# A change to a kernel

A Trainium2 kernel in Tile. Each change is traced through the code before it is run; then its result is given, and at the end why.

## The inputs

From the reference program:

~~~python
kernel_name = 'mk_gps_d1_gnn_r8_e2eb9b'
~~~

The reference program's inputs, by name, type and shape:

~~~text
x: float32 [6250, 256]
src: int32 [106250]
dst: int32 [106250]
edge_attr_64: float32 [106250, 64]
L0_gnn_u: float32 [64, 128]
L0_gnn_W1: float32 [448, 512]
L0_gnn_b1: float32 [512]
L0_gnn_W2: float32 [512, 256]
L0_gnn_b2: float32 [256]
L0_mix_Wq: float32 [4, 256, 256]
L0_mix_Wk: float32 [4, 256, 256]
L0_mix_Wv: float32 [4, 256, 256]
L0_mix_Wo: float32 [4, 256, 256]
L0_mix_bo: float32 [4, 256]
L0_mix_ln1_g: float32 [4, 256]
L0_mix_ln1_b: float32 [4, 256]
L0_mix_W1: float32 [4, 256, 1024]
L0_mix_b1: float32 [4, 1024]
L0_mix_W2: float32 [4, 1024, 256]
L0_mix_b2: float32 [4, 256]
L0_mix_ln2_g: float32 [4, 256]
L0_mix_ln2_b: float32 [4, 256]
L0_ffn_router_w: float32 [32, 256]
L0_ffn_router_b: float32 [32]
L0_ffn_W1: float32 [32, 256, 64]
L0_ffn_b1: float32 [32, 64]
L0_ffn_W2: float32 [32, 64, 256]
L0_ffn_b2: float32 [32, 256]
~~~

## The kernel

This version passes the check below. Parts that the changes do not touch are left out, as marked.

~~~python
from contextlib import ExitStack
import numpy as np
import concourse.bass as bass
import concourse.tile as tile
from concourse import mybir
from concourse._compat import with_exitstack
from concourse.masks import make_identity
F32 = mybir.dt.float32
I32 = mybir.dt.int32
U32 = mybir.dt.uint32
AF = mybir.ActivationFunctionType
ALU = mybir.AluOpType
AX = mybir.AxisListType
PSUM = bass.MemoryType.PSUM
DRAM = bass.MemoryType.DRAM
P = 128
N = 6250
D = 256
E = 106250
DE = 64
NT = (N + P - 1) // P
NG = (N + 511) // 512
HEADS, DH = 8, 32
DEPTH = 4
FF = 1024
NHB = FF // P
GH = 512
NX = 32
XH = 64
EPS = 1e-5
QK_SCALE = DH ** -0.25
ET = (E + P - 1) // P
EB = 4
NEB = (ET + EB - 1) // EB
CB = 2
NTAB = 4
# ... lines 37 to 50 stand in the diff
    const = ctx.enter_context(tc.tile_pool(name="const", bufs=1))
    psum = ctx.enter_context(tc.tile_pool(name="psum", bufs=6, space=PSUM))
    def bank(dtype=F32):
        return psum.tile([P, 512], dtype, name="mm")
    def bank2():
        return psum.tile([P, 2, 512], F32, name="seg", bufs=2)
    ident = const.tile([P, P], F32, name="ident")
    make_identity(nc, ident)
    eps = const.tile([P, 1], F32, name="eps")
# ... lines 60 to 70 stand in the diff
        r = min(P, N - i0 * P)
        return i0, n, r, i0 * P, min(512, N - i0 * P)
    def pairs(n):
        return [(j, min(2, n - j)) for j in range(0, n, 2)]
    def row_bcast(pool, i0, n, name):
        t = pool.tile([P, n], F32, name=name)
        nc.sync.dma_start(out=t, in_=rows[:, i0:i0 + n].to_broadcast([P, n]))
# ... lines 78 to 84 stand in the diff
        rs = small.tile([P, 4], F32, name="rs")
        for j in range(n):
            nc.vector.bn_stats(out=st[:r, j, :], in_=source(j))
# ... lines 88 to 93 stand in the diff
    def transposed(hT, z, n, r, cnt, gcol=None, bcol=None):
        for k in range(2):
            ps = bank()
            for j in range(n):
                nc.tensor.transpose(ps[:, j * P:j * P + r], z[j][:r, k * P:(k + 1) * P], ident[:r, :r])
            if gcol is None:
                nc.scalar.copy(hT[:, k, :cnt], ps[:, :cnt])
            else:
                nc.scalar.activation(hT[:, k, :cnt], ps[:, :cnt], AF.Identity,
                                     bias=col[:, bcol + k:bcol + k + 1], scale=col[:, gcol + k:gcol + k + 1])
    with ExitStack() as body:
        small = body.enter_context(tc.tile_pool(name="small", bufs=3))
        state = body.enter_context(tc.tile_pool(name="state", bufs=1))
        wff = body.enter_context(tc.tile_pool(name="wff", bufs=1))
        ffp = body.enter_context(tc.tile_pool(name="ffp", bufs=1))
        X = state.tile([P, NT, D], F32, name="X")
        qT = state.tile([P, 2, N], F32, name="qT")
        M = state.tile([P, 2, D], F32, name="M")
        FFW, BO, B2 = {}, {}, {}
        def load_w1(l):
            FFW["w1", l] = wff.tile([P, 2, FF], F32, name="w1")
            nc.sync.dma_start(out=FFW["w1", l], in_=w1[l].rearrange("(k p) f -> p k f", p=P))
        def load_w2(l):
            FFW["w2", l] = wff.tile([P, NHB, D], F32, name="w2")
            nc.sync.dma_start(out=FFW["w2", l], in_=w2[l].rearrange("(k p) c -> p k c", p=P))
            B2[l] = row_bcast(wff, (DEPTH + l) * D, D, "b2")
        def load_wo(l):
            FFW["wo", l] = wff.tile([P, 2, D], F32, name="wo")
            nc.sync.dma_start(out=FFW["wo", l], in_=wo[l].rearrange("(k p) c -> p k c", p=P))
        def load_bo(l):
            BO[l] = row_bcast(wff, l * D, D, "bo")
        Z2, HT2 = {}, {}
        def attn_out(l, g):
            i0, n, r, t0, cnt = group(g)
            for j0, m in pairs(n):
                ps = bank().rearrange("p (j d) -> p j d", j=2)
                for j in range(m):
                    c0 = t0 + (j0 + j) * P
                    for k in range(2):
                        nc.tensor.matmul(ps[:r, j, :], qT[:, k, c0:c0 + r], M[:, k, :], start=(k == 0), stop=(k == 1))
                xs = X[:r, i0 + j0:i0 + j0 + m, :]
                nc.vector.tensor_tensor(out=xs, in0=ps[:r, :m, :], in1=xs, op=ALU.add)
                nc.vector.tensor_tensor(out=xs, in0=xs, in1=BO[l][:r].unsqueeze(1).to_broadcast([r, m, D]), op=ALU.add)
            z = [ffp.tile([P, D], F32, name="z2", bufs=4) for _ in range(n)]
            layernorm(small, n, r, lambda j: X[:r, i0 + j, :], lambda j: z[j][:r])
            Z2[g] = z
        def attn_out_t(l, g):
            i0, n, r, t0, cnt = group(g)
            HT2[g] = ffp.tile([P, 2, 512], F32, name="hT2")
            transposed(HT2[g], Z2.pop(g), n, r, cnt, C_G2 + 2 * l, C_B2 + 2 * l)
        HID = {}
        def ff_in(l, g):
            i0, n, r, t0, cnt = group(g)
            h, w = HT2.pop(g), FFW["w1", l]
            HID[g] = []
            for b in range(NHB):
                ps = bank()
                for k in range(2):
                    nc.tensor.matmul(ps[:, :cnt], w[:, k, b * P:(b + 1) * P], h[:, k, :cnt], start=(k == 0), stop=(k == 1))
                hid = ffp.tile([P, 512], F32, name="hid", bufs=NHB)
                c = C_F1 + l * NHB + b
                nc.scalar.activation(hid[:, :cnt], ps[:, :cnt], AF.Gelu, bias=col[:, c:c + 1], scale=1.0)
                HID[g].append(hid)
        def ff_out(l, g):
            i0, n, r, t0, cnt = group(g)
            hid, w = HID.pop(g), FFW["w2", l]
            for j0, m in pairs(n):
                ps = bank().rearrange("p (j d) -> p j d", j=2)
                for j in range(m):
                    c0 = (j0 + j) * P
                    for b in range(NHB):
                        nc.tensor.matmul(ps[:r, j, :], hid[b][:, c0:c0 + r], w[:, b, :], start=(b == 0), stop=(b == NHB - 1))
                xs = X[:r, i0 + j0:i0 + j0 + m, :]
                nc.vector.tensor_tensor(out=xs, in0=ps[:r, :m, :], in1=xs, op=ALU.add)
                nc.vector.tensor_tensor(out=xs, in0=xs, in1=B2[l][:r].unsqueeze(1).to_broadcast([r, m, D]), op=ALU.add)
        with ExitStack() as mix:
            wqp = mix.enter_context(tc.tile_pool(name="wqp", bufs=1))
            ap = mix.enter_context(tc.tile_pool(name="ap", bufs=1))
            ep = mix.enter_context(tc.tile_pool(name="ep", bufs=2))
            for g in range(NG):
                i0, n, r, t0, cnt = group(g)
                nc.sync.dma_start(out=X[:r, i0:i0 + n, :], in_=node_rows(x, i0, n, r))
                if g == 0:
                    WQ = {}
                    def load_wqkv(l):
                        t = wqp.tile([P, 2, 3 * D], F32, name="wqkv")
                        for i, w in enumerate((wq, wv, wk)):
                            nc.sync.dma_start(out=t[:, :, i * D:(i + 1) * D], in_=w[l].rearrange("(k p) c -> p k c", p=P))
                        WQ[l] = t
                    load_wqkv(0)
            srci = ep.tile([P, ET], I32, name="srci", bufs=1)
            srcf = ep.tile([P, ET], F32, name="srcf", bufs=1)
            nc.sync.dma_start(out=srci, in_=src)
            nc.vector.tensor_copy(srcf, srci)
            dumpi = ep.tile([P, 1], I32, name="dumpi", bufs=1)
            dump = ep.tile([P, 1], F32, name="dump", bufs=1)
            nc.gpsimd.iota(dumpi, pattern=[[0, 1]], base=TDUMP, channel_multiplier=1)
            nc.vector.tensor_copy(dump, dumpi)
            earlier = ep.tile([P, P], F32, name="earlier", bufs=1)
            nc.gpsimd.memset(earlier, 1.0)
            nc.gpsimd.affine_select(out=earlier, in_=earlier, compare_op=ALU.is_gt, fill=0.0, base=0,
                                    pattern=[[-1, P]], channel_multiplier=1)
            zero = ep.tile([P, 10 * (DE + 1)], F32, name="zero", bufs=1)
            nc.vector.memset(zero, 0.0)
            for t in tabs:
# ... lines 199 to 205 stand in the diff
                b = steps["load"]
                if b >= NEB:
                    return
                t0 = b * EB
                m = min(CB * EB, ET - t0)
                t = ep.tile([P, CB * EB, DE + 1], F32, name="edge", bufs=3)
                nc.sync.dma_start(out=t[:, :m, :DE], in_=edge[:, t0:t0 + m, :])
                nc.vector.memset(t[:, :m, DE:], 1.0)
                for i in range(CB):
                    EDGE[b + i] = t[:, i * EB:(i + 1) * EB, :]
                steps["load"] = b + CB
            def edge_match():
# ... lines 218 to 225 left out
                for i in range(m):
                    nc.tensor.transpose(ps[:, i, :], srcf[:, t0 + i:t0 + i + 1].to_broadcast([P, P]), ident)
                eq = ep.tile([P, EB, P], F32, name="eq")
                nc.vector.tensor_tensor(out=eq[:, :m], in0=ps[:, :m], in1=idx.unsqueeze(2).to_broadcast([P, m, P]),
                                        op=ALU.is_equal)
                again = ep.tile([P, EB, P], F32, name="again", bufs=1)
                nc.vector.tensor_tensor(out=again[:, :m], in0=eq[:, :m], in1=earlier.unsqueeze(1).to_broadcast([P, m, P]),
                                        op=ALU.mult)
                a = ep.tile([P, EB], F32, name="a")
                nc.vector.tensor_reduce(out=a[:, :m], in_=again[:, :m], axis=AX.X, op=ALU.max)
                nc.vector.scalar_tensor_tensor(out=a[:, :m], in0=idx, scalar=dump, in1=a[:, :m],
                                               op0=ALU.subtract, op1=ALU.mult)
                row = ep.tile([P, EB], I32, name="row", bufs=4)
                nc.vector.tensor_tensor(out=row[:, :m], in0=idx, in1=a[:, :m], op=ALU.subtract)
                EQ[b] = (eq, row, m)
            def edge_add():
                b = steps["add"]
                if b >= steps["match"]:
                    return
                steps["add"] += 1
                eq, row, m = EQ.pop(b)
                e = EDGE.pop(b)
# ... lines 248 to 252 left out
                for i in range(m):
                    nc.gpsimd.indirect_dma_start(
                        out=tabs[i], out_offset=bass.IndirectOffsetOnAxis(ap=row[:, i:i + 1], axis=0),
                        in_=s[:, i, :], in_offset=None, compute_op=ALU.add)
# ... lines 257 to 265 left out
            def norm1(g):
                i0, n, r, t0, cnt = group(g)
                z = [ap.tile([P, D], F32, name="z1", bufs=4) for _ in range(n)]
                layernorm(small, n, r, lambda j: X[:r, i0 + j, :], lambda j: z[j][:r])
                Z1[g] = z
            def norm1_t(l, g):
                i0, n, r, t0, cnt = group(g)
                HT1[g] = ap.tile([P, 2, 512], F32, name="hT1")
                transposed(HT1[g], Z1.pop(g), n, r, cnt, C_G1 + 2 * l, C_B1 + 2 * l)
            def qkv(l, g):
                i0, n, r, t0, cnt = group(g)
                h, w = HT1.pop(g), WQ[l]
                kps = []
                gm = small.tile([P, 2], F32, name="gm")
                for b in range(2):
                    ps = bank()
                    for k in range(2):
                        c = 2 * D + b * P
                        nc.tensor.matmul(ps[:, :cnt], w[:, k, c:c + P], h[:, k, :cnt], start=(k == 0), stop=(k == 1))
                    nc.vector.tensor_reduce(out=gm[:, b:b + 1], in_=ps[:, :cnt], axis=AX.X, op=ALU.max)
                    kps.append(ps)
                alpha = None
                if g:
                    mx = small.tile([P, 2], F32, name="mx")
                    nc.vector.tensor_tensor(out=mx, in0=gm, in1=ctxt["m"], op=ALU.max)
                    alpha = small.tile([P, 2], F32, name="alpha")
                    nc.vector.tensor_tensor(out=alpha, in0=ctxt["m"], in1=mx, op=ALU.subtract)
                    nc.scalar.activation(alpha, alpha, AF.Exp, scale=QK_SCALE)
# ... lines 294 to 296 left out
                nb = small.tile([P, 2], F32, name="nb")
# ... lines 298 to 305 left out
                if g:
                    nc.vector.tensor_tensor(out=ctxt["l"], in0=ctxt["l"], in1=alpha, op=ALU.mult)
                    nc.vector.tensor_tensor(out=ctxt["l"], in0=ctxt["l"], in1=ks, op=ALU.add)
                else:
                    ctxt["l"] = small.tile([P, 2], F32, name="l", bufs=2)
                    nc.vector.tensor_copy(ctxt["l"], ks)
                qs, vs = [], []
                for j in range(n):
                    ps = bank()
                    for k in range(2):
                        nc.tensor.matmul(ps[:r], h[:, k, j * P:j * P + r], w[:, k, :2 * D], start=(k == 0), stop=(k == 1))
                    v = ap.tile([P, D], F32, name="v", bufs=4)
                    nc.scalar.copy(v[:r], ps[:r, D:])
                    q = ap.tile([P, HEADS, DH], F32, name="q", bufs=4)
                    qp = ps[:r, :D].rearrange("p (h d) -> p h d", h=HEADS)
                    qm = small.tile([P, HEADS], F32, name="qm")
                    nc.vector.tensor_reduce(out=qm[:r], in_=qp, axis=AX.X, op=ALU.max)
                    nc.vector.tensor_tensor(out=q[:r], in0=qp, in1=qm[:r].unsqueeze(2).to_broadcast([r, HEADS, DH]),
                                            op=ALU.subtract)
                    nc.scalar.activation(q[:r], q[:r], AF.Exp, scale=QK_SCALE)
                    qs.append(q)
                    vs.append(v)
                for j in range(n):
                    q = qs[j]
                    sm = small.tile([P, HEADS], F32, name="sm")
                    nc.vector.tensor_reduce(out=sm[:r], in_=q[:r], axis=AX.X, op=ALU.add)
                    nc.vector.reciprocal(sm[:r], sm[:r])
                    nc.vector.tensor_tensor(out=q[:r], in0=q[:r], in1=sm[:r].unsqueeze(2).to_broadcast([r, HEADS, DH]),
                                            op=ALU.mult)
                KVQ[g] = (ek, vs, qs, alpha)
            def context(g):
                i0, n, r, t0, cnt = group(g)
                ek, vs, qs, alpha = KVQ.pop(g)
                kt = []
                for b in range(2):
                    ps = bank()
                    for j in range(n):
                        nc.tensor.transpose(ps[:r, j * P:(j + 1) * P], ek[b][:, j * P:j * P + r], ident)
# ... lines 344 to 346 left out
                for k in range(2):
                    ps = bank()
                    for j in range(n):
                        q = qs[j].rearrange("p h d -> p (h d)")
                        nc.tensor.transpose(ps[:, j * P:j * P + r], q[:r, k * P:(k + 1) * P], ident[:r, :r])
                    nc.scalar.copy(qT[:, k, t0:t0 + cnt], ps[:, :cnt])
                ps = bank()[:, :D].rearrange("p (b c) -> p b c", b=2)
# ... lines 354 to 360 left out
                else:
                    for b in range(2):
                        nc.vector.scalar_tensor_tensor(out=ctxt["C"][:, b], in0=ctxt["C"][:, b], scalar=alpha[:, b:b + 1],
                                                       in1=ps[:, b], op0=ALU.mult, op1=ALU.add)
# ... lines 365 to 368 left out
            def context_out(l):
                rl = small.tile([P, 2], F32, name="rl")
                nc.vector.reciprocal(rl, ctxt["l"])
                C = ctxt["C"]
                ps = bank()
                for b in range(2):
                    nc.vector.scalar_tensor_tensor(out=C[:, b], in0=C[:, b], scalar=rl[:, b:b + 1], in1=heads,
                                                   op0=ALU.mult, op1=ALU.mult)
                    nc.tensor.transpose(ps[:, b * P:(b + 1) * P], C[:, b], ident)
                CT = ap.tile([P, 2, P], F32, name="CT")
                nc.vector.tensor_copy(CT, ps[:, :2 * P].rearrange("p (b c) -> p b c", b=2))
                ps = bank().rearrange("p (b c) -> p b c", b=2)
                for b in range(2):
                    nc.tensor.matmul(ps[:, b], CT[:, b], FFW["wo", l][:, b, :], start=True, stop=True)
                nc.vector.tensor_copy(M, ps)
            def start(g):
                i0, n, r, t0, cnt = group(g)
                layernorm(small, n, r, lambda j: X[:r, i0 + j, :], lambda j: X[:r, i0 + j, :])
# ... lines 387 to 389 left out
            load_bo(0)
            load_w1(0)
            load_w2(0)
            for g in range(NG):
                norm1_t(0, g)
                if g + 1 < NG:
                    start(g + 1)
                if g:
                    context(g - 1)
# ... lines 399 to 404 stand in the diff
                attn_out(l, 0)
                attn_out_t(l, 0)
                load_wo(l + 1)
                attn_out(l, 1)
                for g in range(NG):
                    ff_in(l, g)
                    edges()
                    if g + 1 < NG:
                        attn_out_t(l, g + 1)
# ... lines 414 to 431 left out
            while steps["add"] < NEB:
# ... lines 433 to 435 left out
        with ExitStack() as gs:
            gw = gs.enter_context(tc.tile_pool(name="gw", bufs=1))
            gp = gs.enter_context(tc.tile_pool(name="gp", bufs=1))
            gwx = gw.tile([P, 2, GH], F32, name="gwx")
            gwe = gw.tile([DE, GH], F32, name="gwe")
            gwu = gw.tile([P, GH], F32, name="gwu")
            gwo = gw.tile([P, GH // P, D], F32, name="gwo")
            nc.sync.dma_start(out=gwx, in_=gw1[0:D, :].rearrange("(k p) h -> p k h", p=P))
            nc.sync.dma_start(out=gwe, in_=gw1[D:D + DE, :])
            nc.sync.dma_start(out=gwu, in_=gw1[D + DE:, :])
            nc.sync.dma_start(out=gwo, in_=gw2.rearrange("(k p) c -> p k c", p=P))
            gb2 = row_bcast(gw, 2 * DEPTH * D, D, "gb2")
            rb = row_bcast(gw, (2 * DEPTH + 1) * D, NX, "rb")
            rw = gw.tile([P, 2, NX], F32, name="rw")
            nc.sync.dma_start(out=rw, in_=rwt.rearrange("(k p) e -> p k e", p=P))
            gb1 = gw.tile([P, GH // P], F32, name="gb1")
            ps = bank()
# ... lines 453 to 470 stand in the diff
                nc.sync.dma_start(out=xt[:r, :n, :], in_=node_rows(x, i0, n, r))
                tb = gp.tile([P, NTAB, 4, DE + 1], F32, name="tb")
                for i in range(NTAB):
                    nc.sync.dma_start(out=tb[:r, i, :n, :], in_=node_rows(tabs[i], i0, n, r))
                XT[g] = (xt, tb)
            def graph_in(g):
                i0, n, r, t0, cnt = group(g)
                xt, tb = XT[g]
                zx = [gp.tile([P, D], F32, name="zx", bufs=4) for _ in range(n)]
                layernorm(small, n, r, lambda j: xt[:r, j, :], lambda j: zx[j][:r])
                nc.vector.tensor_tensor(out=tb[:r, 0:2, :n], in0=tb[:r, 0:2, :n], in1=tb[:r, 2:4, :n], op=ALU.add)
                nc.vector.tensor_tensor(out=tb[:r, 0, :n], in0=tb[:r, 0, :n], in1=tb[:r, 1, :n], op=ALU.add)
                rc = small.tile([P, 4], F32, name="rc")
                nc.vector.tensor_scalar(out=rc[:r, :n], in0=tb[:r, 0, :n, DE], scalar1=1.0, scalar2=None, op0=ALU.max)
                nc.vector.reciprocal(rc[:r, :n], rc[:r, :n])
                ag = gp.tile([P, 4, DE], F32, name="ag")
                nc.vector.tensor_tensor(out=ag[:r, :n], in0=tb[:r, 0, :n, :DE],
                                        in1=rc[:r, :n].unsqueeze(2).to_broadcast([r, n, DE]), op=ALU.mult)
                ZX[g], AGG[g] = zx, ag
            def graph_hidden(g):
                i0, n, r, t0, cnt = group(g)
                xT = gp.tile([P, 2, 512], F32, name="xT")
                transposed(xT, ZX.pop(g), n, r, cnt)
                ag = AGG.pop(g)
                ps = bank()
                for j in range(n):
                    nc.tensor.transpose(ps[:DE, j * P:j * P + r], ag[:r, j, :], ident[:r, :r])
                aT = gp.tile([DE, 512], F32, name="aT")
                nc.vector.tensor_copy(aT[:, :cnt], ps[:DE, :cnt])
                GHID[g] = []
                for b in range(GH // P):
                    ps = bank()
                    for k in range(2):
                        nc.tensor.matmul(ps[:, :cnt], gwx[:, k, b * P:(b + 1) * P], xT[:, k, :cnt], start=(k == 0), stop=False)
                    nc.tensor.matmul(ps[:, :cnt], gwe[:, b * P:(b + 1) * P], aT[:, :cnt], start=False, stop=True)
                    h = gp.tile([P, 512], F32, name="gh", bufs=GH // P)
                    nc.scalar.activation(h[:, :cnt], ps[:, :cnt], AF.Relu, bias=gb1[:, b:b + 1], scale=1.0)
                    GHID[g].append(h)
            def graph_out(g):
# ... lines 510 to 515 stand in the diff
                        c0 = (j0 + j) * P
                        for b in range(GH // P):
                            nc.tensor.matmul(ps[:r, j, :], h[b][:, c0:c0 + r], gwo[:, b, :], start=(b == 0), stop=(b == GH // P - 1))
# ... lines 519 to 557 stand in the diff
            attn_out(l, 1)
            for g in range(NG):
                ff_in(l, g)
                graph_in(g)
                if g + 1 < NG:
                    attn_out_t(l, g + 1)
                if g:
                    graph_out(g - 1)
                if g + 1 < NG:
                    graph_load(g + 1)
                ff_out(l, g)
                if g + 2 < NG:
                    attn_out(l, g + 2)
                graph_hidden(g)
                if g:
# ... lines 573 to 690 stand in the diff
    edge = np.concatenate([edge, np.zeros((P * ET - E, DE), edge.dtype)]).reshape(P, ET, DE)
    def cols(a):
        return np.asarray(a).reshape(-1, P).T
    col = np.concatenate([cols(i[f"L0_mix_{n}"]) for n in ("ln1_g", "ln1_b", "ln2_g", "ln2_b", "b1")]
                         + [cols(i["L0_gnn_b1"]), cols(i["L0_gnn_u"][0])], axis=1)
    row = np.concatenate([np.asarray(i[n]).reshape(-1)
                          for n in ("L0_mix_bo", "L0_mix_b2", "L0_gnn_b2", "L0_ffn_router_b")])[None]
# ... lines 698 to 707 stand in the diff
    from concourse.bass_utils import run_bass_kernel_spmd
    nc = bacc.Bacc("TRN2", target_bir_lowering=False, num_devices=1)
    arrays, args = {}, []
    for name, a in _laid_out(inputs).items():
        a = np.ascontiguousarray(a)
        arrays[f"in_{name}"] = a
        args.append(nc.dram_tensor(f"in_{name}", a.shape, mybir.dt.from_np(a.dtype), kind="ExternalInput").ap())
    args.append(nc.dram_tensor("out_x", (N, D), F32, kind="ExternalOutput").ap())
    with tile.TileContext(nc) as tc:
        graph_layer_kernel(tc, *args)
    r = run_bass_kernel_spmd(nc, [arrays], core_ids=[0])
    return r.results[0]["out_x"]
~~~

## The check

Each version is built for the chip and then run in the instruction-level simulator with its race detector on. The run must end, and the outputs must be finite and agree with the reference within bounds. A version can fail by a data race, a semaphore race, a deadlock, NaN or inf, wrong values, a read of memory that it has not written, or a refusal by the build. The simulator fills memory that was never written with NaN and refuses most reads of bytes that still belong to an earlier tile. Tile gives a tile its slot at its first write; tiles of one tag take their slots in the order in which the code first writes them, while other ready work may be reordered; a deadlock over slots is found when the kernel is built. The race detector takes semaphore waits and drains, with what follows from them, as order. Queue order serves between TensorE's matmuls and transposes, except in the row-tile case below; on another engine it does not order a compute instruction's write after an earlier compute instruction's read, whatever the distance. It also counts as data races, when nothing orders them, two engines on one PSUM bank and 32-partition quadrant, reads included; two matmuls from different row tiles of one tiling mode into one bank and quadrant; and two Pool instructions in which different Q7 cores both read or both write the same 16 partitions, the cores being counted from each operand's start partition. A wait on an engine's compute instruction covers its earlier compute instructions. Most reads of SBUF or PSUM bytes last written under another tensor's name are refused, padding included.

## Change 1, to the kernel above

~~~diff
--- before.py
+++ after.py
@@ -37,14 +37,18 @@
 TROWS = 6400
 TDUMP = NT * P
 SLOTS = N // P + NX
-XROWS = NT * P
+XCAP = 50 * P
+XCLEAR = 8 * P
+NBIG = N // (XCLEAR + 1)
+XROW = D + 3
+XW = 2 * XH + D + 1
 C_G1, C_B1, C_G2, C_B2 = 0, 8, 16, 24
 C_F1 = 32
 C_GB = 64
 C_U = 68
 NCOL = 69
 @with_exitstack
-def graph_layer_kernel(ctx, tc, x, src, edge, cols, rows, rwt, gw1, gw2, wq, wk, wv, wo, w1, w2, xw1, xw2, out):
+def graph_layer_kernel(ctx, tc, x, src, edge, cols, rows, rwt, gw1, gw2, wq, wk, wv, wo, w1, w2, xw, out):
     nc = tc.nc
     ctx.enter_context(tc.manual_schedule())
     dram = ctx.enter_context(tc.tile_pool(name="dram", bufs=1, space=DRAM))
@@ -60,11 +64,14 @@
     nc.vector.memset(eps, EPS)
     col = const.tile([P, NCOL], F32, name="col")
     nc.sync.dma_start(out=col, in_=cols)
-    expert = const.tile([P, NT], F32, name="expert")
-    rank = const.tile([P, NT], F32, name="rank")
-    run = const.tile([P, NX], F32, name="run")
+    lanes = const.tile([P, P], F32, name="lanes")
+    nc.gpsimd.iota(lanes, pattern=[[1, P]], base=0, channel_multiplier=0, allow_small_or_imprecise_dtypes=True)
+    first = const.tile([P, NX], F32, name="first")
+    nc.gpsimd.iota(first, pattern=[[XCAP, NX]], base=0, channel_multiplier=0, allow_small_or_imprecise_dtypes=True)
+    free = const.tile([P, NX], F32, name="free")
+    spare = const.tile([1, 1], F32, name="spare")
     tabs = [dram.tile([TROWS, DE + 1], F32, name=f"tab{i}") for i in range(NTAB)]
-    x1d = dram.tile([XROWS, D], F32, name="x1d")
+    xtab = dram.tile([NX * XCAP, XROW], F32, name="xtab")
     def group(g):
         i0 = 4 * g
         n = min(4, NT - i0)
@@ -78,7 +85,7 @@
         return t
     def node_rows(t, i0, n, r):
         return t[i0 * P:i0 * P + (n - 1) * P + r, :].rearrange("(j p) d -> p j d", p=r)
-    def layernorm(small, n, r, source, dest):
+    def layernorm(small, n, r, source, dest, keep=None):
         st = small.tile([P, 4, 6], F32, name="st")
         mv = small.tile([P, 4, 2], F32, name="mv")
         sd = small.tile([P, 4], F32, name="sd")
@@ -88,6 +95,9 @@
             nc.vector.bn_aggr(out=mv[:r, j, :], in_=st[:r, j, :])
         nc.scalar.activation(sd[:r, :n], mv[:r, :n, 1], AF.Sqrt, bias=eps[:r], scale=1.0)
         nc.vector.reciprocal(rs[:r, :n], sd[:r, :n])
+        if keep is not None:
+            nc.vector.tensor_copy(keep[:r, :n, 0], mv[:r, :n, 0])
+            nc.vector.tensor_copy(keep[:r, :n, 1], rs[:r, :n])
         for j in range(n):
             nc.vector.tensor_scalar(out=dest(j), in0=source(j), scalar1=mv[:r, j, 0:1], scalar2=rs[:r, j:j + 1],
                                     op0=ALU.subtract, op1=ALU.mult)
@@ -199,7 +209,6 @@
                 tv = t.rearrange("(q p r) c -> q p (r c)", q=TROWS // (P * 10), p=P)
                 for q in range(TROWS // (P * 10)):
                     nc.sync.dma_start(out=tv[q], in_=zero)
-            nc.sync.dma_start(out=x1d[N:XROWS, :], in_=zero[:XROWS - N, :D])
             EDGE, EQ = {}, {}
             steps = {"load": 0, "match": 0, "add": 0}
             def edge_load():
@@ -399,6 +408,9 @@
                 qkv(0, g)
                 edges()
             context(NG - 1)
+            for e in range(NX):
+                nc.sync.dma_start(out=xtab[e * XCAP:e * XCAP + XCLEAR, :].rearrange("(p r) c -> p r c", p=P),
+                                  in_=zero[:, :XROW].unsqueeze(1).to_broadcast([P, XCLEAR // P, XROW]))
             for l in range(DEPTH - 1):
                 context_out(l)
                 load_wqkv(l + 1)
@@ -453,18 +465,18 @@
             for b in range(GH // P):
                 nc.tensor.matmul(ps[:, b:b + 1], gwu[:, b * P:(b + 1) * P], col[:, C_U:C_U + 1], start=True, stop=True)
             nc.vector.tensor_tensor(out=gb1, in0=ps[:, :GH // P], in1=col[:, C_GB:C_GB + GH // P], op=ALU.add)
-            experts = gw.tile([P, NX], F32, name="experts")
-            nc.gpsimd.iota(experts, pattern=[[1, NX]], base=0, channel_multiplier=0, allow_small_or_imprecise_dtypes=True)
             before = gw.tile([P, P], F32, name="before")
             nc.gpsimd.memset(before, 1.0)
             nc.gpsimd.affine_select(out=before, in_=before, compare_op=ALU.is_gt, fill=0.0, base=0,
                                     pattern=[[1, P]], channel_multiplier=-1)
             ones = gw.tile([P, P], F32, name="ones")
             nc.vector.memset(ones, 1.0)
-            nc.vector.memset(run, 0.0)
-            nc.vector.memset(rank, 0.0)
-            nc.vector.memset(expert, -1.0)
-            XT, ZX, AGG, GHID, Z3 = {}, {}, {}, {}, {}
+            nc.vector.tensor_copy(free, first)
+            down = gw.tile([P, NX], F32, name="down")
+            nc.vector.tensor_scalar(out=down, in0=lanes[:, :NX], scalar1=-1.0, scalar2=float(NX), op0=ALU.mult, op1=ALU.add)
+            number = gw.tile([P, NT], I32, name="number")
+            nc.gpsimd.iota(number, pattern=[[P, NT]], base=0, channel_multiplier=1)
+            XT, ZX, AGG, GHID, ROWS = {}, {}, {}, {}, {}
             def graph_load(g):
                 i0, n, r, t0, cnt = group(g)
                 xt = gp.tile([P, 4, D], F32, name="xt", bufs=2)
@@ -510,6 +522,7 @@
                 i0, n, r, t0, cnt = group(g)
                 xt, _ = XT.pop(g)
                 h = GHID.pop(g)
+                rows = gp.tile([P, 4, XROW], F32, name="rows", bufs=1)
                 for j0, m in pairs(n):
                     ps = bank().rearrange("p (j d) -> p j d", j=2)
                     for j in range(m):
@@ -519,39 +532,54 @@
                     xs = X[:r, i0 + j0:i0 + j0 + m, :]
                     nc.vector.tensor_tensor(out=xs, in0=ps[:r, :m, :], in1=xs, op=ALU.add)
                     nc.vector.tensor_tensor(out=xs, in0=xs, in1=gb2[:r].unsqueeze(1).to_broadcast([r, m, D]), op=ALU.add)
-                    nc.vector.tensor_tensor(out=xs, in0=xs, in1=xt[:r, j0:j0 + m, :], op=ALU.add)
-                nc.sync.dma_start(out=node_rows(x1d, i0, n, r), in_=X[:r, i0:i0 + n, :])
-                z = [gp.tile([P, D], F32, name="z3", bufs=4) for _ in range(n)]
-                layernorm(small, n, r, lambda j: X[:r, i0 + j, :], lambda j: z[j][:r])
-                Z3[g] = z
+                    nc.vector.tensor_tensor(out=rows[:r, j0:j0 + m, :D], in0=xs, in1=xt[:r, j0:j0 + m, :], op=ALU.add)
+                nc.vector.tensor_copy(rows[:r, :n, D].bitcast(I32), number[:r, i0:i0 + n])
+                z = gp.tile([P, 4, D], F32, name="z3")
+                layernorm(small, n, r, lambda j: rows[:r, j, :D], lambda j: z[:r, j, :], keep=rows[:, :, D + 1:])
+                ROWS[g] = rows, z
             def route(g):
                 i0, n, r, t0, cnt = group(g)
-                z = Z3.pop(g)
+                rows, z = ROWS.pop(g)
                 zT = gp.tile([P, 2, 512], F32, name="zT")
-                transposed(zT, z, n, r, cnt)
+                transposed(zT, [z[:, j, :] for j in range(n)], n, r, cnt)
+                ps = bank()[:, :n * NX].rearrange("p (j e) -> p j e", e=NX)
                 for j in range(n):
-                    i = i0 + j
-                    ps = bank()
                     for k in range(2):
-                        nc.tensor.matmul(ps[:r, :NX], zT[:, k, j * P:j * P + r], rw[:, k, :], start=(k == 0), stop=(k == 1))
-                    lg = gp.tile([P, NX], F32, name="lg", bufs=2)
-                    nc.vector.tensor_tensor(out=lg[:r], in0=ps[:r, :NX], in1=rb[:r], op=ALU.add)
-                    top = small.tile([P, 8], F32, name="top")
-                    at = small.tile([P, 8], U32, name="at")
-                    ef = expert[:r, i:i + 1]
-                    nc.vector.max(out=top[:r], in_=lg[:r])
-                    nc.vector.max_index(out=at[:r], in_max=top[:r], in_values=lg[:r])
-                    nc.vector.tensor_copy(ef, at[:r, 0:1])
-                    oh = gp.tile([P, NX], F32, name="oh", bufs=2)[:r]
-                    nc.vector.tensor_scalar(out=oh, in0=experts[:r], scalar1=ef, scalar2=None, op0=ALU.is_equal)
-                    ps = bank()
-                    nc.tensor.matmul(ps[:r, :NX], before[:r, :r], oh, start=True, stop=True)
-                    nc.tensor.matmul(ps[:, NX:2 * NX], ones[:r, :], oh, start=True, stop=True)
-                    rk = gp.tile([P, NX], F32, name="rk", bufs=2)
-                    nc.vector.tensor_tensor(out=rk[:r], in0=ps[:r, :NX], in1=run[:r], op=ALU.add)
-                    nc.vector.tensor_tensor(out=rk[:r], in0=rk[:r], in1=oh, op=ALU.mult)
-                    nc.vector.tensor_reduce(out=rank[:r, i:i + 1], in_=rk[:r], axis=AX.X, op=ALU.add)
-                    nc.vector.tensor_tensor(out=run, in0=ps[:, NX:2 * NX], in1=run, op=ALU.add)
+                        nc.tensor.matmul(ps[:r, j, :], zT[:, k, j * P:j * P + r], rw[:, k, :], start=(k == 0), stop=(k == 1))
+                def per_node(a):
+                    return a[:r, :n].unsqueeze(2).to_broadcast([r, n, NX])
+                def per_expert(a):
+                    return a[:r].unsqueeze(1).to_broadcast([r, n, NX])
+                lg = gp.tile([P, 4, NX], F32, name="lg")
+                best = small.tile([P, 4], F32, name="best")
+                nc.vector.tensor_tensor(out=lg[:r, :n], in0=ps[:r], in1=per_expert(rb), op=ALU.add)
+                nc.vector.tensor_reduce(out=best[:r, :n], in_=lg[:r, :n], axis=AX.X, op=ALU.max)
+                nc.vector.tensor_tensor(out=lg[:r, :n], in0=lg[:r, :n], in1=per_node(best), op=ALU.is_equal)
+                nc.vector.tensor_tensor(out=lg[:r, :n], in0=lg[:r, :n], in1=per_expert(down), op=ALU.mult)
+                nc.vector.tensor_reduce(out=best[:r, :n], in_=lg[:r, :n], axis=AX.X, op=ALU.max)
+                oh = gp.tile([P, 4, NX], F32, name="oh")
+                nc.vector.tensor_tensor(out=oh[:r, :n], in0=per_expert(down), in1=per_node(best), op=ALU.is_equal)
+                ps = bank()[:, :n * NX].rearrange("p (j e) -> p j e", e=NX)
+                tot = bank()[:, :NX]
+                nc.tensor.matmul(ps[:r], before[:r, :r], oh[:r, :n], start=True, stop=True)
+                for j in range(n - 1):
+                    nc.tensor.matmul(ps[:r, j + 1:], ones[:r, :r], oh[:r, j:j + 1].to_broadcast([r, n - 1 - j, NX]),
+                                     start=False, stop=True, skip_group_check=True)
+                for j in range(n):
+                    nc.tensor.matmul(tot, ones[:r, :], oh[:r, j], start=(j == 0), stop=(j == n - 1))
+                nc.vector.tensor_tensor(out=lg[:r, :n], in0=ps[:r], in1=per_expert(free), op=ALU.add)
+                nc.vector.tensor_tensor(out=free, in0=tot, in1=free, op=ALU.add)
+                nc.vector.tensor_tensor(out=lg[:r, :n], in0=lg[:r, :n], in1=oh[:r, :n], op=ALU.mult)
+                nc.vector.tensor_reduce(out=best[:r, :n], in_=lg[:r, :n], axis=AX.X, op=ALU.add)
+                to = small.tile([P, 4], I32, name="to")
+                nc.vector.tensor_copy(to[:r, :n], best[:r, :n])
+                for j in range(n):
+                    st = nc.gpsimd.indirect_dma_start(
+                        out=xtab, out_offset=bass.IndirectOffsetOnAxis(ap=to[:r, j:j + 1], axis=0),
+                        in_=rows[:r, j, :], in_offset=None)
+                    tc.declare_no_dep(st.ins, group="xtab", reason="rows of other nodes")
+                    tc.add_to_no_dep_group("xtab", st.ins)
+                    nc.gpsimd.memset(spare, 0.0)
             attn_out(l, 0)
             attn_out_t(l, 0)
             graph_load(0)
@@ -573,118 +601,143 @@
                     route(g - 1)
             graph_out(NG - 1)
             route(NG - 1)
-    small = ctx.enter_context(tc.tile_pool(name="small2", bufs=3))
     mp = ctx.enter_context(tc.tile_pool(name="mp", bufs=1))
     ld = ctx.enter_context(tc.tile_pool(name="ld", bufs=8))
-    lanes = mp.tile([P, P], F32, name="lanes")
-    nc.gpsimd.iota(lanes, pattern=[[1, P]], base=0, channel_multiplier=0, allow_small_or_imprecise_dtypes=True)
-    tokv = mp.tile([P, NT], F32, name="tokv")
-    nc.gpsimd.iota(tokv, pattern=[[P, NT]], base=-N, channel_multiplier=1, allow_small_or_imprecise_dtypes=True)
-    cnt_i = mp.tile([P, NX], I32, name="cnt_i")
-    nc.vector.tensor_scalar(out=cnt_i, in0=run, scalar1=float(P - 1), scalar2=None, op0=ALU.add)
-    nc.vector.tensor_scalar(out=cnt_i, in0=cnt_i, scalar1=7, scalar2=None, op0=ALU.arith_shift_right)
-    tiles = mp.tile([P, NX], F32, name="tiles")
-    nc.vector.tensor_copy(tiles, cnt_i)
+    hbuf = [mp.tile([XH + 1, P], F32, name=f"xh{i}") for i in range(3)]
+    for t in hbuf:
+        nc.vector.memset(t[XH:, :], 1.0)
+    mine = mp.tile([P, 1], F32, name="mine")
+    nc.gpsimd.iota(mine, pattern=[[0, 1]], base=0, channel_multiplier=1, allow_small_or_imprecise_dtypes=True)
+    tok = mp.tile([P, SLOTS], I32, name="tok")
+    nc.gpsimd.iota(tok, pattern=[[0, SLOTS]], base=N, channel_multiplier=0)
+    G, ZT, HX = {}, {}, {}
+    def expert_weights(s):
+        w = ld.tile([P, XW], F32, name="w")
+        if s < NX:
+            nc.sync.dma_start(out=w, in_=xw[s])
+        else:
+            e = nc.sync.value_load(of[s - NX:s - NX + 1, 0:1], min_val=0, max_val=NX - 1)
+            nc.sync.dma_start(out=w, in_=xw[bass.ds(e, 1), :, :].rearrange("o p c -> (o p) c"))
+        G[s] = w
+    def expert_load(s):
+        xg = ld.tile([P, XROW], F32, name="xg")
+        if s < NX:
+            nc.sync.dma_start(out=xg, in_=xtab[s * XCAP:s * XCAP + P, :])
+        else:
+            a = nc.sync.value_load(of[s - NX:s - NX + 1, 1:2], min_val=0, max_val=NX * XCAP - P)
+            nc.sync.dma_start(out=xg, in_=xtab[bass.ds(a, P), :])
+        G[s] = (xg, G[s])
+    ahead = 6
+    for s in range(ahead):
+        expert_weights(s)
+        expert_load(s)
+    count = mp.tile([P, NX], F32, name="count")
+    nc.vector.tensor_tensor(out=count, in0=free, in1=first, op=ALU.subtract)
+    more_i = mp.tile([P, NX], I32, name="more_i")
+    nc.vector.tensor_scalar(out=more_i, in0=count, scalar1=float(P - 1), scalar2=None, op0=ALU.add)
+    nc.vector.tensor_scalar(out=more_i, in0=more_i, scalar1=7, scalar2=None, op0=ALU.arith_shift_right)
+    more = mp.tile([P, NX], F32, name="more")
+    nc.vector.tensor_scalar(out=more, in0=more_i, scalar1=-1.0, scalar2=0.0, op0=ALU.add, op1=ALU.max)
     ends = mp.tile([P, NX], F32, name="ends")
     one_row = mp.tile([P, NX], F32, name="one_row")
     nc.vector.memset(one_row, 1.0)
-    nc.vector.tensor_tensor_scan(out=ends, data0=one_row, data1=tiles, initial=0.0, op0=ALU.mult, op1=ALU.add)
-    offs = mp.tile([P, NX], F32, name="offs")
-    nc.vector.tensor_tensor(out=offs, in0=ends, in1=tiles, op=ALU.subtract)
-    nc.vector.tensor_scalar(out=offs, in0=offs, scalar1=float(P), scalar2=None, op0=ALU.mult)
-    ge = mp.tile([P, SLOTS, NX], F32, name="ge")
-    nc.vector.tensor_tensor(out=ge, in0=ends.unsqueeze(1).to_broadcast([P, SLOTS, NX]),
-                            in1=lanes[:, :SLOTS].unsqueeze(2).to_broadcast([P, SLOTS, NX]), op=ALU.is_le)
-    et = mp.tile([P, SLOTS], F32, name="et")
-    nc.vector.tensor_reduce(out=et, in_=ge, axis=AX.X, op=ALU.add)
-    ei = mp.tile([P, SLOTS], I32, name="ei")
-    nc.vector.tensor_scalar(out=ei, in0=et, scalar1=float(NX - 1), scalar2=None, op0=ALU.min)
-    onehot = mp.tile([P, NT, NX], F32, name="onehot")
-    nc.vector.tensor_tensor(out=onehot, in0=lanes[:, :NX].unsqueeze(1).to_broadcast([P, NT, NX]),
-                            in1=expert.unsqueeze(2).to_broadcast([P, NT, NX]), op=ALU.is_equal)
-    nc.vector.tensor_tensor(out=onehot, in0=onehot, in1=offs.unsqueeze(1).to_broadcast([P, NT, NX]), op=ALU.mult)
-    pos = mp.tile([P, NT], F32, name="pos")
-    nc.vector.tensor_reduce(out=pos, in_=onehot, axis=AX.X, op=ALU.add)
-    posi = mp.tile([P, NT], I32, name="posi")
-    nc.vector.tensor_tensor(out=posi, in0=pos, in1=rank, op=ALU.add)
-    hi_i = mp.tile([P, NT], I32, name="hi_i")
-    lo_i = mp.tile([P, NT], I32, name="lo_i")
-    nc.vector.tensor_scalar(out=hi_i, in0=posi, scalar1=7, scalar2=None, op0=ALU.arith_shift_right)
-    nc.vector.tensor_scalar(out=lo_i, in0=posi, scalar1=P - 1, scalar2=None, op0=ALU.bitwise_and)
-    hi = mp.tile([P, NT], F32, name="hi")
-    lo = mp.tile([P, NT], F32, name="lo")
-    nc.vector.tensor_copy(hi, hi_i)
-    nc.vector.tensor_copy(lo, lo_i)
-    sps = bank()
-    for i in range(NT):
-        r = min(P, N - i * P)
-        a = small.tile([P, P], F32, name="a")
-        b = small.tile([P, SLOTS], F32, name="b")
-        nc.vector.tensor_scalar(out=a[:r], in0=lanes[:r], scalar1=lo[:r, i:i + 1], scalar2=None, op0=ALU.is_equal)
-        nc.vector.tensor_scalar(out=b[:r], in0=lanes[:r, :SLOTS], scalar1=hi[:r, i:i + 1], scalar2=tokv[:r, i:i + 1],
-                                op0=ALU.is_equal, op1=ALU.mult)
-        nc.tensor.matmul(sps[:, :SLOTS], a[:r], b[:r], start=(i == 0), stop=(i == NT - 1))
-    tok = mp.tile([P, SLOTS], I32, name="tok")
-    nc.vector.tensor_scalar(out=tok, in0=sps[:, :SLOTS], scalar1=float(N), scalar2=None, op0=ALU.add)
-    hbuf = [mp.tile([XH + 1, P], F32, name=f"xh{i}") for i in range(3)]
-    for t in hbuf:
-        nc.vector.memset(t[XH:, :], 1.0)
-    G, ZT, HX = {}, {}, {}
-    def expert_load(s):
-        xg = ld.tile([P, D], F32, name="xg")
-        nc.gpsimd.indirect_dma_start(out=xg, out_offset=None, in_=x1d,
-                                     in_offset=bass.IndirectOffsetOnAxis(ap=tok[:, s:s + 1], axis=0))
-        e = nc.sync.value_load(ei[0:1, s:s + 1], min_val=0, max_val=NX - 1)
-        wa = ld.tile([P, 2, XH], F32, name="wa")
-        nc.sync.dma_start(out=wa, in_=xw1[bass.ds(e, 1), :, :].rearrange("o (p k) h -> p (o k) h", k=2))
-        wb = ld.tile([XH + 1, D + 1], F32, name="wb")
-        nc.sync.dma_start(out=wb, in_=xw2[bass.ds(e, 1), :, :].rearrange("o h c -> (o h) c"))
-        G[s] = (xg, wa, wb)
-    def expert_norm(s):
-        xg = G[s][0]
-        ZT[s] = z = ld.tile([P, D], F32, name="z")
-        layernorm(small, 1, P, lambda j: xg, lambda j: z)
-    def expert_norm_t(s):
-        zv = ZT[s].rearrange("p (c k) -> p c k", k=2)
+    nc.vector.tensor_tensor_scan(out=ends, data0=one_row, data1=more, initial=0.0, op0=ALU.mult, op1=ALU.add)
+    which = mp.tile([P, 1], F32, name="which")
+    sel = mp.tile([P, NX], F32, name="sel")
+    nc.vector.tensor_scalar(out=sel, in0=ends, scalar1=mine, scalar2=None, op0=ALU.is_le)
+    nc.vector.tensor_reduce(out=which, in_=sel, axis=AX.X, op=ALU.add)
+    nc.vector.tensor_scalar(out=which, in0=which, scalar1=float(NX - 1), scalar2=None, op0=ALU.min)
+    nc.vector.tensor_scalar(out=sel, in0=lanes[:, :NX], scalar1=which, scalar2=None, op0=ALU.is_equal)
+    skip = mp.tile([P, NX], F32, name="skip")
+    nc.vector.tensor_tensor(out=skip, in0=ends, in1=more, op=ALU.subtract)
+    at = mp.tile([P, 4], F32, name="at")
+    nc.vector.tensor_tensor(out=skip, in0=skip, in1=sel, op=ALU.mult)
+    nc.vector.tensor_reduce(out=at[:, 0:1], in_=skip, axis=AX.X, op=ALU.add)
+    nc.vector.tensor_tensor(out=at[:, 0:1], in0=mine, in1=at[:, 0:1], op=ALU.subtract)
+    nc.vector.tensor_scalar(out=at[:, 0:1], in0=at[:, 0:1], scalar1=1.0, scalar2=float(P), op0=ALU.add, op1=ALU.mult)
+    nc.vector.tensor_tensor(out=sel, in0=sel, in1=count, op=ALU.mult)
+    nc.vector.tensor_reduce(out=at[:, 2:3], in_=sel, axis=AX.X, op=ALU.add)
+    nc.vector.tensor_tensor(out=at[:, 2:3], in0=at[:, 2:3], in1=at[:, 0:1], op=ALU.subtract)
+    nc.vector.scalar_tensor_tensor(out=at[:, 1:2], in0=at[:, 2:3], scalar=0.0, in1=at[:, 0:1], op0=ALU.is_gt, op1=ALU.mult)
+    of = mp.tile([P, 2], I32, name="of")
+    nc.vector.tensor_copy(of[:, 0:1], which)
+    nc.vector.scalar_tensor_tensor(out=of[:, 1:2], in0=which, scalar=float(XCAP), in1=at[:, 1:2], op0=ALU.mult, op1=ALU.add)
+    big = mp.tile([P, NX], F32, name="big")
+    nth = mp.tile([P, NX], F32, name="nth")
+    nc.vector.tensor_scalar(out=big, in0=count, scalar1=float(XCLEAR), scalar2=None, op0=ALU.is_gt)
+    nc.vector.tensor_tensor_scan(out=nth, data0=one_row, data1=big, initial=0.0, op0=ALU.mult, op1=ALU.add)
+    each = mp.tile([P, NBIG, NX], F32, name="each")
+    part = mp.tile([P, NBIG, NX], F32, name="part")
+    full = [P, NBIG, NX]
+    nc.vector.tensor_tensor(out=each, in0=nth.unsqueeze(1).to_broadcast(full),
+                            in1=lanes[:, 1:NBIG + 1].unsqueeze(2).to_broadcast(full), op=ALU.is_equal)
+    nc.vector.tensor_tensor(out=each, in0=each, in1=big.unsqueeze(1).to_broadcast(full), op=ALU.mult)
+    own = mp.tile([P, NBIG], F32, name="own")
+    row = mp.tile([P, NBIG], F32, name="row")
+    nc.vector.tensor_tensor(out=part, in0=each, in1=count.unsqueeze(1).to_broadcast(full), op=ALU.mult)
+    nc.vector.tensor_reduce(out=own, in_=part, axis=AX.X, op=ALU.add)
+    nc.vector.tensor_tensor(out=part, in0=each, in1=free.unsqueeze(1).to_broadcast(full), op=ALU.mult)
+    nc.vector.tensor_reduce(out=row, in_=part, axis=AX.X, op=ALU.add)
+    rest = mp.tile([P, NBIG], I32, name="rest")
+    nc.vector.tensor_scalar(out=rest, in0=own, scalar1=-1.0, scalar2=None, op0=ALU.mult)
+    nc.vector.tensor_scalar(out=rest, in0=rest, scalar1=P - 1, scalar2=None, op0=ALU.bitwise_and)
+    nc.vector.tensor_scalar(out=own, in0=rest, scalar1=mine, scalar2=float(1 << 21), op0=ALU.is_le, op1=ALU.mult)
+    nc.vector.tensor_tensor(out=row, in0=row, in1=own, op=ALU.add)
+    blank = mp.tile([P, XROW], F32, name="blank")
+    nc.vector.memset(blank, 0.0)
+    rows_i = mp.tile([P, NBIG], I32, name="rows_i")
+    nc.vector.tensor_scalar(out=rows_i, in0=row, scalar1=mine, scalar2=None, op0=ALU.add)
+    for k in range(NBIG):
+        nc.gpsimd.indirect_dma_start(out=xtab, out_offset=bass.IndirectOffsetOnAxis(ap=rows_i[:, k:k + 1], axis=0),
+                                     in_=blank, in_offset=None, bounds_check=NX * XCAP - 1, oob_is_err=False)
+    ps = bank()
+    nc.tensor.transpose(ps[:, :SLOTS - NX], at[:SLOTS - NX, 2:3].to_broadcast([SLOTS - NX, P]), ident[:SLOTS - NX, :SLOTS - NX])
+    used = mp.tile([P, SLOTS], I32, name="used")
+    nc.vector.tensor_scalar(out=used[:, :NX], in0=count, scalar1=mine, scalar2=None, op0=ALU.is_gt)
+    nc.vector.tensor_scalar(out=used[:, NX:], in0=ps[:, :SLOTS - NX], scalar1=mine, scalar2=None, op0=ALU.is_gt)
+    def expert_t(s):
+        xg, w = G[s]
+        z = ld.tile([P, D], F32, name="z", bufs=4)
+        nc.vector.tensor_scalar(out=z, in0=xg[:, :D], scalar1=xg[:, D + 1:D + 2], scalar2=xg[:, D + 2:D + 3],
+                                op0=ALU.subtract, op1=ALU.mult)
+        zv = z.rearrange("p (c k) -> p c k", k=2)
         ps = bank()
         for k in range(2):
             nc.tensor.transpose(ps[:, k * P:(k + 1) * P], zv[:, :, k], ident)
-        ZT[s] = zT = ld.tile([P, 2, P], F32, name="zT")
+        ZT[s] = zT = ld.tile([P, 2, P], F32, name="zT", bufs=4)
         nc.scalar.copy(zT, ps[:, :2 * P].rearrange("p (k c) -> p k c", k=2))
+        nc.vector.copy_predicated(out=tok[:, s:s + 1], mask=used[:, s:s + 1], data=xg[:, D:D + 1].bitcast(I32))
     def expert_hidden(s):
-        xg, wa, wb = G[s]
+        xg, w = G[s]
         zT = ZT.pop(s)
         ps = bank()
         for k in range(2):
-            nc.tensor.matmul(ps[:XH, :P], wa[:, k, :], zT[:, k, :], start=(k == 0), stop=(k == 1))
+            nc.tensor.matmul(ps[:XH, :P], w[:, k * XH:(k + 1) * XH], zT[:, k, :], start=(k == 0), stop=(k == 1))
         h = hbuf[s % 3]
-        nc.scalar.activation(h[:XH, :], ps[:XH, :P], AF.Relu, bias=wb[:XH, D:D + 1], scale=1.0)
+        nc.scalar.activation(h[:XH, :], ps[:XH, :P], AF.Relu, bias=w[:XH, XW - 1:], scale=1.0)
         HX[s] = h
     def expert_out(s):
-        xg, wa, wb = G.pop(s)
+        xg, w = G.pop(s)
         h = HX.pop(s)
         ps = bank()
-        nc.tensor.matmul(ps[:, :D], h, wb[:, :D], start=True, stop=True)
-        o = ld.tile([P, D], F32, name="o")
-        nc.vector.scalar_tensor_tensor(out=o, in0=ps[:, :D], scalar=0.0, in1=xg, op0=ALU.max, op1=ALU.add)
+        nc.tensor.matmul(ps[:, :D], h, w[:XH + 1, 2 * XH:2 * XH + D], start=True, stop=True)
+        o = ld.tile([P, D], F32, name="o", bufs=4)
+        nc.vector.scalar_tensor_tensor(out=o, in0=ps[:, :D], scalar=0.0, in1=xg[:, :D], op0=ALU.max, op1=ALU.add)
         st = nc.gpsimd.indirect_dma_start(out=out, out_offset=bass.IndirectOffsetOnAxis(ap=tok[:, s:s + 1], axis=0),
                                           in_=o, in_offset=None, bounds_check=N - 1, oob_is_err=False)
         tc.declare_no_dep(st.ins, group="out", reason="rows of other nodes")
         tc.add_to_no_dep_group("out", st.ins)
-    ahead = 4
-    for s in range(ahead):
-        expert_load(s)
-    for s in range(SLOTS + 3):
+        nc.gpsimd.memset(spare, 0.0)
+    for s in range(SLOTS + 2):
         if s + ahead < SLOTS:
+            expert_weights(s + ahead)
             expert_load(s + ahead)
-        if s >= 3:
-            expert_out(s - 3)
-        if 2 <= s < SLOTS + 2:
-            expert_hidden(s - 2)
+        if s >= 2:
+            expert_out(s - 2)
         if 1 <= s < SLOTS + 1:
-            expert_norm_t(s - 1)
+            expert_hidden(s - 1)
         if s < SLOTS:
-            expert_norm(s)
+            expert_t(s)
 def _laid_out(i):
     src = np.concatenate([i["src"], np.full(P * ET - E, N, i["src"].dtype)]).reshape(P, ET)
     edge = i["edge_attr_64"]
@@ -698,10 +751,12 @@
     b1 = np.asarray(i["L0_ffn_b1"])
     xw2 = np.concatenate([i["L0_ffn_W2"], i["L0_ffn_b2"][:, None, :]], axis=1)
     xw2 = np.concatenate([xw2, np.concatenate([b1, np.zeros((NX, 1), b1.dtype)], axis=1)[:, :, None]], axis=2)
+    xw2 = np.concatenate([xw2, np.zeros((NX, P - XH - 1, D + 1), b1.dtype)], axis=1)
+    xw = np.concatenate([np.asarray(i["L0_ffn_W1"]).reshape(NX, P, 2 * XH), xw2], axis=2)
     return {
         "x": i["x"], "src": src, "edge": edge, "cols": col, "rows": row, "rwt": np.asarray(i["L0_ffn_router_w"]).T,
         "gw1": i["L0_gnn_W1"], "gw2": i["L0_gnn_W2"], "wq": i["L0_mix_Wq"], "wk": i["L0_mix_Wk"], "wv": i["L0_mix_Wv"],
-        "wo": i["L0_mix_Wo"], "w1": i["L0_mix_W1"], "w2": i["L0_mix_W2"], "xw1": i["L0_ffn_W1"], "xw2": xw2,
+        "wo": i["L0_mix_Wo"], "w1": i["L0_mix_W1"], "w2": i["L0_mix_W2"], "xw": xw,
     }
 def kernel(**inputs):
     import concourse.bacc as bacc
~~~

### Trace

1. Inventory, in diff order.
- Constants: XCAP=6400, XCLEAR=1024, NBIG=6250//1025=6, XROW=259, XW=385; arguments xw1/xw2 become xw.
- Const pool: `lanes`, `first`, `free`, `spare` replace `expert`, `rank`, `run`. DRAM `xtab` [204800, 259] replaces `x1d`.
- `layernorm` gains `keep`. The x1d padding write goes; 32 clears of xtab come.
- gw pool: `down`, `number`. gp tags: `rows`, `z3` [P,4,256], `lg`, `oh`.
- `graph_out` fills `rows`. `route` works on whole groups, with one PSUM logits bank, one rank bank and one total bank, then n scatters, each followed by `memset(spare)`.
- Tail: loads of `w` and `xg` (8 slots), slot arithmetic, blank scatters, `used`, `expert_t`, ahead=6, output lag 2. Host packs xw.

2. Clears. `zero` is [P, 650], so `zero[:, :XROW]` exists. The target is 1024 rows as p=128, r=8, and the source broadcasts to [128, 8, 259]. `ep` is still open at that point. Shapes match.

3. `graph_out`, g=0: n=4, r=128. Columns 0..255 of `rows` come from the add, 256 from `number`, and 257 and 258 from `keep=rows[:, :, D + 1:]`. The scatter reads `rows[:r, j, :]`, all 259 columns written. For g=12, i0=48, n=1, r=106; the same holds on 106 partitions. The local `rows` does not disturb `row_bcast`, which closes over the outer argument.

4. Is one `rows` slot enough? Iteration g calls `graph_out(g - 1)` and ends with `route(g - 1)`; the next `graph_out` follows. One group is alive at a time, in `rows`, `z3` and `zT` alike.

5. Rank sums. `start=True` covers all n*32 columns, clearing the bank bits and setting its own columns. Later `start=False` matmuls add to columns j+1 onward. For n=4 the widths are 96, 64, 32; for n=1 none. Per the Trainium skill's PSUM page, a matmul without first_mm adds where the bit is set. `tot` is another bank with its own start, so it clears nothing here. `lg` reads `free` before `free` is updated. Ties go to the lowest index through `down` = 32-e, giving exactly one hot entry.

6. SBUF in the graph phase, in bytes per partition, tiles rounded to 32. Const is 1632. Visible small tags come to about 1700. State is 50176+50016+2048=102240. wff 8192+8192+1024+2048+1024=20480. ffp 4096+4096+16384=24576. gw 4096+2048+2048+4096+1024+128+256+32+512+512+128+224=15104. gp 8192+4160+4096+1024+4096+2048+8192+4160+4096+4096+512+512=45184. The total is about 210900 against about 212800. `heads` is allocated in lines left out; even 512 more fits, with roughly 1.4 KiB spare. Narrow, but it closes on the visible sum.

7. Is any xtab row read unwritten? Static slots read rows 0..127 of an expert, all cleared. An extra slot reads whole 128-row blocks up to the rounded count. For count ≤1024 these lie in the clear; for count 1025, row 1152 is the end and the blanks must cover 127 rows: `rest` = (-1025)&127 = 127, so partitions 0..126 write free+p. Partition 127 gets +2^21 and falls to `bounds_check`. At most six experts exceed 1024. With no k-th big expert, rest=0 and every lane is out of range. Capacity 6400 holds 6272.

8. Extra slots. The sum of ceil(c/128)-1 is at most 48 = SLOTS-NX. For an unused slot `which` clamps to 31 and at0 ≥ (more+1)*128 ≥ count, so at2 ≤ 0 and `at[:, 1:2]` is 0: a read of cleared or filled rows with `used` 0. `tok` stays 6250 and is dropped by `bounds_check=N - 1`. A zero row gives z=0, and finite values throughout.

9. Order on xtab. Scatters carry `declare_no_dep` only within group "xtab". The clears are outside it, so the first scatter waits for them, and later scatters are issued behind it on the Pool queue. Loads 0..5 are ordinary readers, and the blank scatters are ordinary writers after them. Whether the tracker keeps every grouped writer for a later reader is builder behaviour not printed; nothing printed drops them.

10. `spare` is [1,1] on partition 0, written only by Pool and always through the same core. No conflict between different Q7 cores.

11. Weights. W1 reshaped to (128, 2*64) makes `w[:, k*XH:(k+1)*XH]` rows 2p+k, matching `zv[:, :, k]`. W2 with b2 fills 65 rows at columns 128..383. b1 sits in column 384, read as `w[:XH, XW - 1:]`. Padding of 63 rows gives 128. `h` has 65 partitions, row 64 being ones.

12. `expert_t` operands. `copy_predicated` has int32 out, mask and data, all at partition 0. Node numbers are below 2^24, and DMA carries the bits. The transpose of `at[:48, 2:3]` broadcast gives [128, 48], matching `used[:, NX:]`. `value_load` now starts at partitions 0..47; the Trainium skill does not say that a register load is limited there.

13. Slots of `w` and `xg`: 8. Iteration s first writes load s+6, then runs `expert_out(s - 2)`. At s=2, load 8 needs the slot of 0, whose last readers are in `expert_out(0)`, later in the code. That is nine live tiles over eight slots; before, s-3..s+4 was exactly eight. Is it a cycle? The SP load waits for PE and DVE work of slot 0. That work needs load 0, `zT` 0 and `hbuf[0]`, none behind SP's load 8. At s=40, load 46 waits for `expert_out(38)`, whose load was issued long before. At the end no load remains. So no hardware cycle exists. At build, other ready work may pass a load awaiting its slot, and `expert_out(0)` is such work. Only a strictly global order under `tc.manual_schedule()` would turn it into a deadlock, and the printed lines do not show that.

14. `z`, `zT`, `o` with 4 slots: z(s) is read in its own step, zT(s) one step later, and `o` is held by its scatter alone. `hbuf[s % 3]` is written at s+1 and read at s+2. All fit.

15. Weighing. Values, coverage of xtab, PSUM use and space all close. The riskiest new access is load s+6 over the slot of s-2, which closes because `expert_out(s - 2)` depends on nothing behind that load; the residual risk is a slot deadlock at build under the manual schedule. Next come the grouped scatters before the xtab loads, ordered by the ordinary reader in `expert_load`. The forecast is a pass, held with moderate confidence.

Verdict before the run: it passes the check (chance of passing: 60 in 100).

### Result

The version passed the check. It also gave the right result on a Trainium2 chip.

## Why change 1 passed

A near version produced NaN or inf:

~~~text
NonfiniteError: xtab_84 has 19943 nan elements, 60.15625%
~~~

From that version to this one (the hunks that bear on the fault; one other is left out):

~~~diff
--- before.py
+++ after.py
@@ -38,5 +38,7 @@
 TDUMP = NT * P
 SLOTS = N // P + NX
-XCAP = NT * P
+XCAP = 50 * P
+XCLEAR = 8 * P
+NBIG = N // (XCLEAR + 1)
 XROW = D + 3
 XW = 2 * XH + D + 1
@@ -407,4 +409,7 @@
                 edges()
             context(NG - 1)
+            for e in range(NX):
+                nc.sync.dma_start(out=xtab[e * XCAP:e * XCAP + XCLEAR, :].rearrange("(p r) c -> p r c", p=P),
+                                  in_=zero[:, :XROW].unsqueeze(1).to_broadcast([P, XCLEAR // P, XROW]))
             for l in range(DEPTH - 1):
                 context_out(l)
@@ -650,14 +656,39 @@
     nc.vector.tensor_tensor(out=at[:, 0:1], in0=mine, in1=at[:, 0:1], op=ALU.subtract)
     nc.vector.tensor_scalar(out=at[:, 0:1], in0=at[:, 0:1], scalar1=1.0, scalar2=float(P), op0=ALU.add, op1=ALU.mult)
-    of = mp.tile([P, 2], I32, name="of")
-    nc.vector.tensor_copy(of[:, 0:1], which)
-    nc.vector.tensor_scalar(out=at[:, 1:2], in0=which, scalar1=float(XCAP), scalar2=None, op0=ALU.mult)
-    nc.vector.tensor_tensor(out=at[:, 1:2], in0=at[:, 1:2], in1=at[:, 0:1], op=ALU.add)
-    nc.vector.tensor_scalar(out=of[:, 1:2], in0=at[:, 1:2], scalar1=float(NX * XCAP - P), scalar2=None, op0=ALU.min)
-    for s in range(ahead):
-        expert_load(s)
     nc.vector.tensor_tensor(out=sel, in0=sel, in1=count, op=ALU.mult)
     nc.vector.tensor_reduce(out=at[:, 2:3], in_=sel, axis=AX.X, op=ALU.add)
     nc.vector.tensor_tensor(out=at[:, 2:3], in0=at[:, 2:3], in1=at[:, 0:1], op=ALU.subtract)
+    nc.vector.scalar_tensor_tensor(out=at[:, 1:2], in0=at[:, 2:3], scalar=0.0, in1=at[:, 0:1], op0=ALU.is_gt, op1=ALU.mult)
+    of = mp.tile([P, 2], I32, name="of")
+    nc.vector.tensor_copy(of[:, 0:1], which)
+    nc.vector.scalar_tensor_tensor(out=of[:, 1:2], in0=which, scalar=float(XCAP), in1=at[:, 1:2], op0=ALU.mult, op1=ALU.add)
+    big = mp.tile([P, NX], F32, name="big")
+    nth = mp.tile([P, NX], F32, name="nth")
+    nc.vector.tensor_scalar(out=big, in0=count, scalar1=float(XCLEAR), scalar2=None, op0=ALU.is_gt)
+    nc.vector.tensor_tensor_scan(out=nth, data0=one_row, data1=big, initial=0.0, op0=ALU.mult, op1=ALU.add)
+    each = mp.tile([P, NBIG, NX], F32, name="each")
+    part = mp.tile([P, NBIG, NX], F32, name="part")
+    full = [P, NBIG, NX]
+    nc.vector.tensor_tensor(out=each, in0=nth.unsqueeze(1).to_broadcast(full),
+                            in1=lanes[:, 1:NBIG + 1].unsqueeze(2).to_broadcast(full), op=ALU.is_equal)
+    nc.vector.tensor_tensor(out=each, in0=each, in1=big.unsqueeze(1).to_broadcast(full), op=ALU.mult)
+    own = mp.tile([P, NBIG], F32, name="own")
+    row = mp.tile([P, NBIG], F32, name="row")
+    nc.vector.tensor_tensor(out=part, in0=each, in1=count.unsqueeze(1).to_broadcast(full), op=ALU.mult)
+    nc.vector.tensor_reduce(out=own, in_=part, axis=AX.X, op=ALU.add)
+    nc.vector.tensor_tensor(out=part, in0=each, in1=free.unsqueeze(1).to_broadcast(full), op=ALU.mult)
+    nc.vector.tensor_reduce(out=row, in_=part, axis=AX.X, op=ALU.add)
+    rest = mp.tile([P, NBIG], I32, name="rest")
+    nc.vector.tensor_scalar(out=rest, in0=own, scalar1=-1.0, scalar2=None, op0=ALU.mult)
+    nc.vector.tensor_scalar(out=rest, in0=rest, scalar1=P - 1, scalar2=None, op0=ALU.bitwise_and)
+    nc.vector.tensor_scalar(out=own, in0=rest, scalar1=mine, scalar2=float(1 << 21), op0=ALU.is_le, op1=ALU.mult)
+    nc.vector.tensor_tensor(out=row, in0=row, in1=own, op=ALU.add)
+    blank = mp.tile([P, XROW], F32, name="blank")
+    nc.vector.memset(blank, 0.0)
+    rows_i = mp.tile([P, NBIG], I32, name="rows_i")
+    nc.vector.tensor_scalar(out=rows_i, in0=row, scalar1=mine, scalar2=None, op0=ALU.add)
+    for k in range(NBIG):
+        nc.gpsimd.indirect_dma_start(out=xtab, out_offset=bass.IndirectOffsetOnAxis(ap=rows_i[:, k:k + 1], axis=0),
+                                     in_=blank, in_offset=None, bounds_check=NX * XCAP - 1, oob_is_err=False)
     ps = bank()
     nc.tensor.transpose(ps[:, :SLOTS - NX], at[:SLOTS - NX, 2:3].to_broadcast([SLOTS - NX, P]), ident[:SLOTS - NX, :SLOTS - NX])
~~~

`expert_load` always fetches 128 whole rows of `xtab`, while the scatters in `route` write only as many rows as an expert has nodes. The last block of an expert is therefore usually part unwritten.

The near version had neither clears nor blank scatters. Its message fits this: one [128, 259] block has 33152 elements, and 19943 = 77 × 259, so 77 of 128 rows were never written and 51 were. The expert is not named; likely it is a partly filled block, since an unused one would be wholly NaN.

Three pieces of code close it. The loop over `xtab[e * XCAP:e * XCAP + XCLEAR, :]` zeroes the first 1024 rows of every expert before the scatters. For larger experts, of which at most `N // (XCLEAR + 1)` = 6 exist, the scatter of `blank` writes from `free` to the block's end. `op0=ALU.is_gt, op1=ALU.mult` sends an unused extra slot to offset 0, inside the clear, where the near version only clamped to `NX * XCAP - P`. A zero row then stays finite and `used` keeps it out of `tok`.

The deciding rule is the check's own: memory never written holds NaN. The near version was stopped by its message in the simulator; its run on a chip is not shown.

The trace in hindsight. Steps 7 and 8 decided it: clears up to 1024, `rest` = 127 for a count of 1025, six large experts at most, and offset 0 for an unused slot; all recount correctly. The sum in step 6 recounts to about 210900 of about 212800, though its line for `heads` is left out. Step 15 ranks load s+6 as riskiest, whereas the near version shows that coverage of `xtab` was the place that broke. The pass settles the doubts left open: the ninth `xg` tile over eight slots in step 13 builds, the grouped scatters of step 9 raised no race against the loads, and `value_load` from partitions above 0 in step 12 is accepted.

To carry over. When a change reads fixed-size blocks from a table filled by a data-dependent scatter, check who writes the rows past each count before the load: for a partly filled block, for the largest counts and for unused slots.
